# A change to a kernel

A Trainium2 kernel in Tile for eight cores. Each change is traced through the code before it is run; then its result is given, and at the end why.

## The inputs

From the reference program:

~~~python
kernel_name = 'mk_macaron_d1_jaxref_r8_10a83b'
~~~

The reference program's inputs, by name, type and shape, before any split over the cores:

~~~text
L0_attn_x: bfloat16 [16, 512, 128]
L0_attn_Wq: bfloat16 [128, 128]
L0_attn_bq: bfloat16 [128]
L0_attn_Wk: bfloat16 [128, 128]
L0_attn_bk: bfloat16 [128]
L0_attn_Wv: bfloat16 [128, 128]
L0_attn_bv: bfloat16 [128]
L0_attn_Wo: bfloat16 [128, 128]
L0_attn_bo: bfloat16 [128]
L0_attn_rel_emb: bfloat16 [511, 8]
L0_ffn_ln_gamma: bfloat16 [128]
L0_ffn_ln_beta: bfloat16 [128]
L0_ffn_router_w: bfloat16 [8, 128]
L0_ffn_gate_up_w: bfloat16 [8, 768, 128]
L0_ffn_down_w: bfloat16 [8, 128, 384]
L0_ffn_shared_gate_up_w: bfloat16 [256, 128]
L0_ffn_shared_down_w: bfloat16 [128, 128]
~~~

## The kernel

This version passes the check below.

~~~python
import numpy as np
from contextlib import ExitStack
import concourse.bass as bass
import concourse.tile as tile
from concourse import mybir
BF = mybir.dt.bfloat16
F32 = mybir.dt.float32
U32 = mybir.dt.uint32
AF = mybir.ActivationFunctionType
OP = mybir.AluOpType
AX = mybir.AxisListType
EPS = 1e-5
RS8 = float(1 / np.sqrt(8.0))
def input_shard_spec():
    return {"L0_attn_x": (("core_a", "core_b", "hbm"), None, None)}
def kernel(tc, ins, outs):
    nc = tc.nc
    out = outs[0]
    x_in = ins["L0_attn_x"]
    def const(name, arr, dt):
        return nc.inline_tensor(np.ascontiguousarray(arr.astype(mybir.dt.np(dt))), name=name)
    pi = np.arange(128)
    m8 = (((pi % 64) // 8)[:, None] == np.arange(8)[None, :]).astype(np.float32)
    c_f = const("c_f", np.concatenate([np.eye(128), m8, np.tile(np.arange(8.0), (128, 1))], 1), F32)
    oh = np.zeros((128, 8, 128), np.float32)
    for i in range(8):
        for d in range(8):
            for rho in range(2):
                oh[d, i, 64 * rho + 8 * i + d] = 1
    sw = np.zeros((128, 4, 128), np.float32)
    for t in range(4):
        for c in range(4):
            for d in range(8):
                sw[(4 * t + c) * 8 + d, t, 32 * c + d] = 1
    ss = np.zeros((128, 128), np.float32)
    for m in range(128):
        ss[32 * (m // 32) + 8, m] = 1
    tri = (pi[:, None] < pi[None, :]).astype(np.float32)
    c_e = const("c_e", np.concatenate([np.eye(128), tri, np.tile(np.arange(1.0, 65.0), (128, 1))], 1), BF)
    c_b = const("c_b", np.concatenate([oh.reshape(128, 1024), sw.reshape(128, 512), ss], 1), BF)
    with ExitStack() as st:
        cp = st.enter_context(tc.sbuf_pool(name="cp", bufs=1))
        wp = st.enter_context(tc.sbuf_pool(name="wp", bufs=3))
        pp = st.enter_context(tc.psum_pool(name="pp", bufs=3))
        pa2 = st.enter_context(tc.psum_pool(name="pa2", bufs=2))
        def ctile(shape, dt, name):
            return cp.tile(shape, dt, name=name)
        def aux(dt=F32, n=512):
            return pa2.tile([128, n], dt, name="aux")
        xs = ctile([128, 2, 4, 128], BF, "xs")
        cf = ctile([128, 144], F32, "cf")
        cb16 = ctile([128, 1664], BF, "cb16")
        vv_ = ctile([48, 128], BF, "vv_")
        brow = ctile([1, 128], BF, "brow")
        relr = ctile([128, 4, 8], BF, "relr")
        guT = ctile([128, 1, 6144], BF, "guT")
        dnT = ctile([128, 3, 1024], BF, "dnT")
        sguT = ctile([128, 1, 256], BF, "sguT")
        sdnT = ctile([128, 1, 128], BF, "sdnT")
        wq = ctile([128, 4, 128], BF, "wqkvo")
        nc.vector.memset(vv_[:], 0.0)
        nc.gpsimd.memset(relr[:], 0.0)
        for b in range(2):
            (nc.sync if b == 0 else nc.gpsimd).dma_start(out=xs[:, b].rearrange("p (h c) d -> p h c d", c=2), in_=x_in[b].rearrange("(h p c) d -> p h c d", h=2, c=2))
        nc.scalar.dma_start(out=cf[:], in_=c_f[:, :])
        ce = ctile([128, 320], BF, "ce")
        nc.scalar.dma_start(out=ce[:], in_=c_e[:, :])
        row = lambda n: ins[n][:].rearrange("(o d) -> o d", o=1)
        nc.scalar.dma_start(out=vv_[0:1, :], in_=row("L0_ffn_ln_gamma"))
        nc.scalar.dma_start(out=vv_[1:2, :], in_=row("L0_ffn_ln_beta"))
        nc.scalar.dma_start(out=vv_[2:10, :], in_=ins["L0_ffn_router_w"][:, :])
        nc.gpsimd.dma_start(out=vv_[10:11, :], in_=row("L0_attn_bv"))
        for w, n in enumerate(["L0_attn_bq", "L0_attn_bk"]):
            nc.gpsimd.dma_start(out=vv_[12 + 2 * w:14 + 2 * w, :].rearrange("g (r e) -> g r e", r=2),
                                in_=ins[n][:].rearrange("(g o e) -> g o e", g=2, o=1).to_broadcast([2, 2, 64]))
        nc.gpsimd.dma_start(out=vv_[32:48, :].rearrange("h (i d) -> h i d", d=8),
                            in_=ins["L0_attn_bq"][:].rearrange("(h o d) -> h o d", d=8, o=1).to_broadcast([16, 16, 8]))
        guw = ins["L0_ffn_gate_up_w"].rearrange("e f d -> (e f) d")
        nc.sync.dma_start_transpose(out=sguT[:], in_=ins["L0_ffn_shared_gate_up_w"][:, :])
        nc.sync.dma_start_transpose(out=sdnT[:], in_=ins["L0_ffn_shared_down_w"][:, :])
        for q in range(4):
            nc.sync.dma_start_transpose(out=guT[:, :, 1536 * q:1536 * q + 1536], in_=guw[1536 * q:1536 * q + 1536, :])
            if q == 0:
                nc.sync.dma_start_transpose(out=dnT[:], in_=ins["L0_ffn_down_w"].rearrange("e d f -> (e d) f"))
        rel = ins["L0_attn_rel_emb"]
        nc.sync.dma_start(out=cb16[:], in_=c_b[:, :])
        nc.sync.dma_start(out=brow[:], in_=row("L0_attn_bo"))
        nc.sync.dma_start(out=relr[:, 0:3, :], in_=rel[0:384, :].rearrange("(k p) d -> p k d", p=128))
        nc.sync.dma_start(out=relr[0:127, 3, :], in_=rel[384:511, :])
        for i, n in enumerate(["Wq", "Wk", "Wv", "Wo"]):
            nc.sync.dma_start_transpose(out=wq[:, i:i + 1, :], in_=ins["L0_attn_" + n][:, :])
        identf = cf[:, 0:128]
        m8f = cf[:, 128:136]
        iota8 = cf[:, 136:144]
        identb = ce[:, 0:128]
        tri_b = ce[:, 128:256]
        iota1 = ce[:, 256:320]
        flg = ctile([128, 4], F32, "flg")
        mhalf = ctile([128, 8], F32, "mhalf")
        nc.vector.memset(mhalf[:], -0.5)
        ones = ctile([1, 128], BF, "ones")
        nc.vector.memset(ones[:], 1.0)
        vps = aux(BF)
        nc.tensor.transpose(vps[:, 0:48], vv_[:], ce[0:48, 0:48])
        col = ctile([128, 48], F32, "col")
        nc.vector.tensor_copy(col[:], vps[:, 0:48])
        gam, bet, rT = col[:, 0:1], col[:, 1:2], col[:, 2:10]
        bkc = ctile([128, 2], F32, "bkc")
        nc.vector.tensor_scalar(out=bkc[:], in0=col[:, 14:16], scalar1=RS8, scalar2=None, op0=OP.mult)
        m8b = ctile([128, 8], BF, "m8b")
        nc.vector.tensor_copy(m8b[:], m8f)
        x1 = ctile([128, 2, 4, 128], F32, "x1")
        x2 = ctile([128, 2, 4, 128], F32, "x2")
        res = ctile([128, 2, 4, 128], BF, "res")
        T = ctile([128, 1016], BF, "T")
        crow = ctile([1, 128], BF, "crow")
        wqr = ctile([128, 16, 8, 8], BF, "wqr")
        woP = ctile([128, 4, 128], BF, "woP")
        va_ = [ctile([128, 4, 16, 32], BF, f"va{i}") for i in range(2)]
        for i in range(2):
            nc.vector.memset(va_[i][:], 0.0)
            nc.vector.memset(va_[i][:, :, :, 8:9], 1.0)
        def attn_setup():
            eps_ = aux(BF)
            for k in range(4):
                nc.tensor.transpose(eps_[0:8, 128 * k:128 * k + 128], relr[:, k, :], identb)
            ext = ctile([8, 1024], BF, "ext")
            nc.vector.tensor_copy(ext[:, 0:256], eps_[0:8, 255:511])
            nc.vector.tensor_copy(ext[:, 256:767], eps_[0:8, 0:511])
            nc.vector.tensor_copy(ext[:, 767:1024], ext[:, 766:767].to_broadcast([8, 257]))
            for s, n in ((0, 512), (512, 504)):
                tps = aux()
                for i in range(8):
                    nc.tensor.matmul(tps[:, 0:n], lhsT=cb16[0:8, 128 * i:128 * i + 128], rhs=ext[:, s + 7 - i:s + 7 - i + n], start=i == 0, stop=i == 7)
                nc.scalar.copy(out=T[:, s:s + n], in_=tps[:, 0:n])
            cps = aux()
            bvb = ctile([128, 1], BF, "bvb")
            nc.vector.tensor_copy(bvb[:], col[:, 10:11])
            nc.tensor.matmul(cps[0:1, 0:128], lhsT=bvb[:], rhs=wq[:, 3, :], start=True, stop=True)
            nc.vector.tensor_tensor(out=crow[:], in0=cps[0:1, 0:128], in1=brow[:], op=OP.add)
            nc.gpsimd.tensor_copy(out=wqr[:], in_=wq[:, 0, :].rearrange("p (h o d) -> p h o d", h=16, o=1).to_broadcast([128, 16, 8, 8]))
            wps = aux()
            for t in range(4):
                nc.tensor.matmul(wps[:, 128 * t:128 * t + 128], lhsT=cb16[:, 1024 + 128 * t:1152 + 128 * t], rhs=wq[:, 3, :], start=True, stop=True)
            nc.vector.tensor_copy(woP[:], wps[:].rearrange("p (t o) -> p t o", t=4))
        def stats(src, b):
            mv = wp.tile([128, 4, 2], F32, name="mv")
            for c in range(4):
                bs = wp.tile([128, 6], F32, name="bs")
                nc.vector.bn_stats(out=bs[:], in_=src[:, b, c, :])
                nc.vector.bn_aggr(out=mv[:, c, :], in_=bs[:])
            return mv
        def ffn_prep(src, b, k, st):
            mv = stats(src, b)
            vv = wp.tile([128, 4], F32, name="vv")
            nc.vector.tensor_scalar(out=vv[:], in0=mv[:, :, 1], scalar1=1.0 + EPS, scalar2=EPS * EPS, op0=OP.mult, op1=OP.add)
            rs = wp.tile([128, 4], F32, name="rs")
            nc.gpsimd.tensor_tensor(out=rs[:], in0=vv[:], in1=mhalf[:, 0:4], op=OP.pow)
            yield
            xn = wp.tile([128, 4, 128], F32, name="xn", bufs=1)
            for c in range(4):
                nc.vector.tensor_scalar(out=xn[:, c], in0=src[:, b, c, :], scalar1=mv[:, c, 0:1], scalar2=rs[:, c:c + 1], op0=OP.subtract, op1=OP.mult)
            xnb = wp.tile([128, 4, 128], BF, name="xnb", bufs=2)
            nc.gpsimd.tensor_copy(out=xnb[:], in_=xn[:])
            yield
            tps = aux()
            for c in range(4):
                nc.tensor.transpose(tps[:, 128 * c:128 * c + 128], xn[:, c], identf)
            nT = wp.tile([128, 512], F32, name="nT", bufs=1)
            nc.scalar.activation(out=nT[:], in_=tps[:], func=AF.Identity, scale=gam, bias=bet)
            nTb = wp.tile([128, 512], BF, name="nTb", bufs=2)
            nc.vector.tensor_scalar(out=nTb[:], in0=tps[:], scalar1=gam, scalar2=bet, op0=OP.mult, op1=OP.add)
            st["nTb"] = nTb
            yield
            lps = aux()
            for c in range(4):
                nc.tensor.matmul(lps[:, 8 * c:8 * c + 8], lhsT=nT[:, 128 * c:128 * c + 128], rhs=rT, start=True, stop=True)
            lg = wp.tile([128, 4, 8], F32, name="lg")
            nc.vector.tensor_copy(lg[:], lps[:, 0:32].rearrange("p (c e) -> p c e", c=4))
            mx = wp.tile([128, 4, 8], F32, name="mx")
            mi = wp.tile([128, 4, 8], U32, name="mi")
            for c in range(4):
                nc.vector.max(out=mx[:, c, :], in_=lg[:, c, :])
            sh = wp.tile([128, 4, 8], F32, name="sh")
            nc.gpsimd.tensor_tensor(out=sh[:], in0=mx[:], in1=mx[:, :, 0:1].to_broadcast([128, 4, 8]), op=OP.subtract)
            nc.scalar.activation(out=sh[:], in_=sh[:], func=AF.Tanh, scale=0.5)
            for c in range(4):
                nc.vector.max_index(out=mi[:, c, :], in_max=mx[:, c, :], in_values=lg[:, c, :])
            mif = wp.tile([128, 4, 2], F32, name="mif")
            nc.vector.tensor_copy(mif[:], mi[:, :, 0:2])
            ohk = wp.tile([128, 2, 8, 4], F32, name="oh")
            for k2 in range(2):
                nc.vector.tensor_tensor(out=ohk[:, k2], in0=iota8.rearrange("p (e o) -> p e o", o=1).to_broadcast([128, 8, 4]),
                                        in1=mif[:, :, k2].rearrange("p (o c) -> p o c", o=1).to_broadcast([128, 8, 4]), op=OP.is_equal)
            sel = wp.tile([128, 32], BF, name="sel")
            nc.vector.tensor_tensor(out=sel[:].rearrange("p (e c) -> p e c", c=4), in0=ohk[:, 0], in1=ohk[:, 1], op=OP.add)
            yield
            rps = aux()
            nc.tensor.matmul(rps[:, 0:32], lhsT=tri_b, rhs=sel[:], start=True, stop=True)
            q1 = wp.tile([128, 32], BF, name="q1")
            nc.vector.scalar_tensor_tensor(out=q1[:], in0=rps[:, 0:32], scalar=1.0, in1=sel[:], op0=OP.add, op1=OP.mult)
            D = wp.tile([128, 8, 4, 64], BF, name="D", bufs=1)
            nc.vector.tensor_tensor(out=D[:].rearrange("p e c s -> p (e c) s"), in0=iota1.rearrange("p (o s) -> p o s", o=1).to_broadcast([128, 32, 64]),
                                    in1=q1[:].rearrange("p (e o) -> p e o", o=1).to_broadcast([128, 32, 64]), op=OP.is_equal)
            nc.vector.tensor_reduce(out=flg[:, k:k + 1], in_=q1[:], axis=AX.X, op=OP.max)
            yield
            Xg = wp.tile([128, 8, 4, 64], BF, name="Xg", bufs=2)
            st["Xg"] = Xg
            for cp in range(2):
                dps = pp.tile([128, 1024], F32, name="S")
                for cc in range(2):
                    nc.tensor.matmul(dps[:, 512 * cc:512 * cc + 512], lhsT=xnb[:, 2 * cp + cc], rhs=D[:, :, 2 * cp + cc, :], start=True, stop=True)
                o_ = Xg[:, :, 2 * cp:2 * cp + 2, :].rearrange("p e c s -> p c e s")
                i_ = dps[:].rearrange("p (c e s) -> p c e s", c=2, e=8)
                if cp == 0:
                    nc.scalar.activation(out=o_, in_=i_, func=AF.Identity, scale=gam, bias=bet)
                else:
                    nc.vector.tensor_scalar(out=o_, in0=i_, scalar1=gam, scalar2=bet, op0=OP.mult, op1=OP.add)
            yield
            ex = wp.tile([128, 4, 8], F32, name="ex")
            nc.vector.tensor_scalar(out=ex[:], in0=sh[:], scalar1=-1.0, scalar2=1.0, op0=OP.mult, op1=OP.add)
            nc.vector.reciprocal(out=ex[:], in_=ex[:])
            nc.vector.scalar_tensor_tensor(out=ex[:], in0=sh[:], scalar=1.0, in1=ex[:], op0=OP.add, op1=OP.mult)
            zz = wp.tile([128, 4, 1], F32, name="zz")
            nc.vector.tensor_reduce(out=zz[:], in_=ex[:], axis=AX.X, op=OP.add)
            nc.vector.reciprocal(out=zz[:], in_=zz[:])
            p2 = wp.tile([128, 4], F32, name="p2")
            nc.vector.scalar_tensor_tensor(out=p2[:], in0=ex[:, :, 1], scalar=-1.0, in1=zz[:, :, 0], op0=OP.add, op1=OP.mult)
            nc.scalar.activation(out=p2[:], in_=p2[:], func=AF.Tanh, scale=-0.5)
            g = wp.tile([128, 2, 4], F32, name="g")
            for k2 in range(2):
                nc.vector.tensor_scalar(out=g[:, k2, :], in0=p2[:], scalar1=0.5 - k2, scalar2=0.5, op0=OP.mult, op1=OP.add)
            comb = wp.tile([128, 32], BF, name="comb")
            for k2 in range(2):
                nc.vector.tensor_tensor(out=ohk[:, k2], in0=ohk[:, k2], in1=g[:, k2, :].rearrange("p (o c) -> p o c", o=1).to_broadcast([128, 8, 4]), op=OP.mult)
            nc.vector.tensor_tensor(out=comb[:].rearrange("p (e c) -> p e c", c=4), in0=ohk[:, 0], in1=ohk[:, 1], op=OP.add)
            yield
            Dg = wp.tile([128, 8, 4, 64], BF, name="Dg", bufs=1)
            for q in range(4):
                nc.gpsimd.tensor_tensor(out=Dg[:, 2 * q:2 * q + 2].rearrange("p e c s -> p (e c) s"), in0=D[:, 2 * q:2 * q + 2].rearrange("p e c s -> p (e c) s"),
                                        in1=comb[:, 8 * q:8 * q + 8].rearrange("p (e o) -> p e o", o=1).to_broadcast([128, 8, 64]), op=OP.mult)
            st["Dg"] = Dg
            yield
        def ffn_main(src, dst, b, st):
            nTb, Xg = st["nTb"], st["Xg"]
            hs = {}
            Y = wp.tile([128, 8, 2, 128], BF, name="Y", bufs=1)
            yp = {}
            def gu(j):
                ps = pp.tile([128, 1024], F32, name="S")
                if j == 0:
                    nc.tensor.matmul(ps[:, 0:512], lhsT=sguT[:, 0, 0:128], rhs=nTb[:], start=True, stop=True)
                    nc.tensor.matmul(ps[:, 512:1024], lhsT=sguT[:, 0, 128:256], rhs=nTb[:], start=True, stop=True)
                else:
                    for half in range(2):
                        for i in range(2):
                            e, k = divmod(2 * (j - 1) + i, 3)
                            o = 768 * e + 384 * half + 128 * k
                            nc.tensor.matmul(ps[:, 512 * half + 256 * i:512 * half + 256 * i + 256], lhsT=guT[:, 0, o:o + 128],
                                             rhs=Xg[:, e].rearrange("p c s -> p (c s)"), start=i == 0, stop=i == 1, skip_group_check=True)
                sg = wp.tile([128, 512], BF, name="sg")
                nc.scalar.activation(out=sg[:], in_=ps[:, 0:512], func=AF.Silu)
                h = wp.tile([128, 512], BF, name="h", bufs=4)
                nc.vector.tensor_tensor(out=h[:], in0=sg[:], in1=ps[:, 512:1024], op=OP.mult)
                hs[j] = h
            def down(j):
                h = hs.pop(j)
                for i in range(2):
                    e, k = divmod(2 * (j - 1) + i, 3)
                    if e % 2 == 0 and k == 0:
                        yp[0] = aux()
                    for cp in range(2):
                        o = 256 * (e % 2) + 128 * cp
                        nc.tensor.matmul(yp[0][:, o:o + 128], lhsT=h[:, 256 * i + 128 * cp:256 * i + 128 * cp + 128], rhs=dnT[:, k, 128 * e:128 * e + 128],
                                         start=e % 2 == 0 and k == 0 and cp == 0, stop=k == 2, skip_group_check=True)
                    if e % 2 == 1 and k == 2:
                        o_ = Y[:, e - 1:e + 1].rearrange("p e c d -> p (e c d)")
                        nc.scalar.copy(out=o_, in_=yp[0][:])
            C = wp.tile([128, 8, 2, 128], BF, name="C", bufs=1)
            def ctrans(half):
                Dg = st["Dg"]
                cps = aux(BF, 1024)
                for i in range(8):
                    e, cp = 4 * half + i // 2, i % 2
                    nc.tensor.transpose(cps[:, 128 * i:128 * i + 128], Dg[:, e, 2 * cp:2 * cp + 2, :].rearrange("p c s -> p (c s)"), identb)
                nc.vector.tensor_copy(C[:, 4 * half:4 * half + 4].rearrange("p e c t -> p (e c t)"), cps[:])
            order = list(range(1, 13)) + [0]
            LAG = 2
            for n in range(len(order) + LAG):
                if n < len(order):
                    gu(order[n])
                if n >= LAG and order[n - LAG] != 0:
                    down(order[n - LAG])
                if n == 7:
                    ctrans(0)
                if n == 10:
                    ctrans(1)
                yield
            cmb = pp.tile([128, 1024], F32, name="S")
            for e in range(8):
                for cp in range(2):
                    for cc in range(2):
                        o = 512 * cc + 128 * cp
                        nc.tensor.matmul(cmb[:, o:o + 128], lhsT=C[64 * cc:64 * cc + 64, e, cp, :], rhs=Y[64 * cc:64 * cc + 64, e, cp, :],
                                         start=e == 0 and cp == 0, stop=False, skip_group_check=True)
            h = hs.pop(0)
            for c in range(4):
                o = 512 * (c % 2) + 128 * (c // 2)
                nc.tensor.matmul(cmb[:, o:o + 128], lhsT=h[:, 128 * c:128 * c + 128], rhs=sdnT[:, 0, :], start=False, stop=True, skip_group_check=True)
            for cc in range(2):
                nc.vector.scalar_tensor_tensor(out=dst[:, b].rearrange("p (q r) d -> p r q d", r=2)[:, cc], in0=cmb[:, 512 * cc:512 * cc + 256].rearrange("p (q d) -> p q d", d=128), scalar=0.5,
                                               in1=src[:, b].rearrange("p (q r) d -> p r q d", r=2)[:, cc], op0=OP.mult, op1=OP.add)
            yield
        def evac(on_act, out_, in_, bias, scale=None):
            if on_act:
                nc.scalar.activation(out=out_, in_=in_, func=AF.Identity, bias=bias, scale=1.0 if scale is None else scale)
            elif scale is None:
                nc.vector.tensor_scalar(out=out_, in0=in_, scalar1=bias, scalar2=None, op0=OP.add)
            else:
                nc.vector.tensor_scalar(out=out_, in0=in_, scalar1=scale, scalar2=bias, op0=OP.mult, op1=OP.add)
        def attn_prep(b, act, st):
            mv = stats(x1, b)
            vv = wp.tile([128, 4], F32, name="vv")
            nc.vector.tensor_scalar(out=vv[:], in0=mv[:, :, 1], scalar1=EPS, scalar2=None, op0=OP.add)
            rs = wp.tile([128, 4], F32, name="rs")
            nc.gpsimd.tensor_tensor(out=rs[:], in0=vv[:], in1=mhalf[:, 0:4], op=OP.pow)
            yield
            xn = wp.tile([128, 4, 128], BF, name="xnb", bufs=2)
            for c in range(4):
                nc.vector.tensor_scalar(out=xn[:, c], in0=x1[:, b, c, :], scalar1=mv[:, c, 0:1], scalar2=rs[:, c:c + 1], op0=OP.subtract, op1=OP.mult)
            yield
            xaT = wp.tile([128, 512], BF, name="xaT", bufs=2)
            tps = aux(BF)
            for c in range(4):
                nc.tensor.transpose(tps[:, 128 * c:128 * c + 128], xn[:, c], identb)
            nc.vector.tensor_copy(xaT[:].rearrange("d (h p c) -> d h c p", h=2, c=2), tps[:].rearrange("d (h c p) -> d h c p", h=2, c=2))
            xaP = xaT[:].rearrange("d (u r l) -> d r u l", r=2, l=32)
            yield
            va = va_[b]
            vps = aux()
            for rc in range(4):
                nc.tensor.matmul(vps[:, 128 * rc:128 * rc + 128], lhsT=xaT[:, 128 * rc:128 * rc + 128], rhs=wq[:, 2, :], start=True, stop=True)
            nc.vector.tensor_copy(va[:, :, :, 0:8], vps[:].rearrange("p (r h d) -> p r h d", r=4, h=16))
            yield
            KT = wp.tile([128, 2, 512], BF, name="KT", bufs=2)
            for hg in range(2):
                kps = aux()
                for rho in range(2):
                    nc.tensor.matmul(kps[64 * rho:64 * rho + 64, :], lhsT=wq[:, 1, 64 * hg:64 * hg + 64], rhs=xaT[:], start=True, stop=True)
                evac(act, KT[:, hg, :], kps[:], bkc[:, hg:hg + 1], RS8)
                yield
            QH = wp.tile([128, 2, 8, 8, 32], BF, name="QH", bufs=2)
            qps = aux()
            for hg in range(2):
                for rho in range(2):
                    nc.tensor.matmul(qps[64 * rho:64 * rho + 64, 256 * hg:256 * hg + 256], lhsT=wq[:, 0, 64 * hg:64 * hg + 64], rhs=xaP[:, rho], start=True, stop=True)
            q2 = wp.tile([128, 2, 8, 32], BF, name="q2", bufs=1)
            for hg in range(2):
                evac(act, q2[:, hg], qps[:, 256 * hg:256 * hg + 256].rearrange("p (u l) -> p u l", u=8), col[:, 12 + hg:13 + hg])
            yield
            for j in range(8):
                nc.vector.tensor_scalar(out=QH[:, :, :, j, :].rearrange("p g u l -> p (g u) l"), in0=q2[:].rearrange("p g u l -> p (g u) l"), scalar1=m8f[:, j:j + 1], scalar2=None, op0=OP.mult)
            yield
            QL = wp.tile([128, 32, 16, 8], BF, name="QL", bufs=2)
            mk = m8b[:].rearrange("p (o i) -> p o i", o=1)
            for hp in range(8):
                lp = aux()
                for hh in range(2):
                    h = 2 * hp + hh
                    for rho in range(2):
                        nc.tensor.matmul(lp[64 * rho:64 * rho + 64, 256 * hh:256 * hh + 256], lhsT=wqr[:, h].rearrange("p i d -> p (i d)"), rhs=xaP[:, rho], start=True, stop=True)
                for hh in range(2):
                    h = 2 * hp + hh
                    if act:
                        qh = wp.tile([128, 32, 8], BF, name="qh", bufs=4)
                        nc.scalar.activation(out=qh[:].rearrange("p g i -> p (g i)"), in_=lp[:, 256 * hh:256 * hh + 256], func=AF.Identity, bias=col[:, 32 + h:33 + h])
                        nc.gpsimd.tensor_tensor(out=QL[:, :, h, :], in0=qh[:], in1=mk.to_broadcast([128, 32, 8]), op=OP.mult)
                    else:
                        nc.vector.scalar_tensor_tensor(out=QL[:, :, h, :], in0=lp[:, 256 * hh:256 * hh + 256].rearrange("p (g i) -> p g i", i=8),
                                                       scalar=col[:, 32 + h:33 + h], in1=mk.to_broadcast([128, 32, 8]), op0=OP.add, op1=OP.mult)
                yield
            st.update(va=va, KT=KT, QH=QH, QL=QL)
        def scores(b, lh, st, ps_):
            KT, QH, QL = st["KT"], st["QH"], st["QL"]
            P = wp.tile([128, 4, 16, 256], BF, name="P", bufs=2)
            ps_["P"] = P
            for rc in range(4):
                for uu in range(4):
                    u = 4 * lh + uu
                    ps = pp.tile([128, 1024], F32, name="S")
                    for hg in range(2):
                        for rho in range(2):
                            nc.tensor.matmul(ps[:, 512 * rho + 256 * hg:512 * rho + 256 * hg + 256], lhsT=KT[64 * rho:64 * rho + 64, hg, 128 * rc:128 * rc + 128],
                                             rhs=QH[64 * rho:64 * rho + 64, hg, u].rearrange("p j l -> p (j l)"), start=hg == 0, stop=False, skip_group_check=True)
                    for lg in range(4):
                        for rho in range(2):
                            l0 = 64 * u + 32 * rho + 8 * lg
                            y0 = 128 * rc - l0 + 504
                            ov = ps[:, 512 * rho:512 * rho + 512].rearrange("p (h l) -> p h l", h=16)[:, :, 8 * lg:8 * lg + 8]
                            nc.tensor.matmul(ov, lhsT=T[64 * rho:64 * rho + 64, y0:y0 + 128],
                                             rhs=QL[64 * rho:64 * rho + 64, 4 * u + lg].rearrange("p h i -> p (h i)"), start=False, stop=lg == 3, skip_group_check=True)
                    nc.scalar.activation(out=P[:, rc, :, 64 * uu:64 * uu + 64].rearrange("p h (r l) -> p r h l", r=2),
                                         in_=ps[:].rearrange("p (r h l) -> p r h l", r=2, h=16), func=AF.Exp)
                    yield
        def post(b, lh, st, ps_):
            va, P = st["va"], ps_["P"]
            oU = wp.tile([128, 4, 256], BF, name="oU", bufs=1)
            for tp in range(2):
                av = aux()
                for t in range(2):
                    for rc in range(4):
                        for c in range(4):
                            nc.tensor.matmul(av[32 * c:32 * c + 32, 256 * t:256 * t + 256], lhsT=va[:, rc, 4 * (2 * tp + t) + c, :], rhs=P[:, rc, 4 * (2 * tp + t) + c, :],
                                             start=rc == 0 and t == 0, stop=rc == 3, skip_group_check=True)
                    if t == 0:
                        yield
                nc.vector.tensor_copy(oU[:, 2 * tp:2 * tp + 2, :], av[:].rearrange("p (t l) -> p t l", t=2))
                yield
            oT = wp.tile([128, 4, 256], BF, name="oT", bufs=1)
            for tp in range(2):
                sm = aux()
                nc.tensor.matmul(sm[:], lhsT=cb16[:, 1536:1664], rhs=oU[:, 2 * tp:2 * tp + 2, :].rearrange("p t l -> p (t l)"), start=True, stop=True)
                rcp = wp.tile([128, 512], F32, name="rcp", bufs=1)
                nc.vector.reciprocal(out=rcp[:], in_=sm[:])
                nc.vector.tensor_tensor(out=oT[:, 2 * tp:2 * tp + 2, :].rearrange("p t l -> p (t l)"), in0=oU[:, 2 * tp:2 * tp + 2, :].rearrange("p t l -> p (t l)"), in1=rcp[:], op=OP.mult)
            yield
            aps = aux()
            for c in range(2):
                for t in range(4):
                    nc.tensor.matmul(aps[:, 128 * c:128 * c + 128], lhsT=oT[:, t, :].rearrange("p (l c) -> p c l", c=2)[:, c, :], rhs=woP[:, t, :], start=t == 0 and c == 0, stop=False, skip_group_check=True)
                nc.tensor.matmul(aps[:, 128 * c:128 * c + 128], lhsT=ones[:], rhs=crow[:], start=False, stop=True, skip_group_check=True)
            nc.vector.tensor_tensor(out=x2[:, b, 2 * lh:2 * lh + 2].rearrange("p c d -> p (c d)"), in0=aps[:, 0:256], in1=x1[:, b, 2 * lh:2 * lh + 2].rearrange("p c d -> p (c d)"), op=OP.add)
            yield
        def setup_gen():
            attn_setup()
            yield
        def chain(*gs):
            for g in gs:
                yield from g
        def lazy(f, *a):
            yield from f(*a)
        def run(main, side=None, skip=0, every=1):
            n = 0
            for _ in main:
                n += 1
                if side is not None and n > skip and (n - skip) % every == 0:
                    next(side, None)
            if side is not None:
                for _ in side:
                    pass
        F = [dict() for _ in range(4)]
        A = [dict() for _ in range(2)]
        R = [[dict(), dict()] for _ in range(2)]
        run(ffn_prep(xs, 0, 0, F[0]))
        run(ffn_main(xs, x1, 0, F[0]), chain(ffn_prep(xs, 1, 1, F[1]), setup_gen()), 1)
        run(ffn_main(xs, x1, 1, F[1]), attn_prep(0, True, A[0]), 1)
        run(scores(0, 0, A[0], R[0][0]), attn_prep(1, False, A[1]), 1)
        run(scores(0, 1, A[0], R[0][1]), post(0, 0, A[0], R[0][0]), 1, 2)
        run(scores(1, 0, A[1], R[1][0]), chain(post(0, 1, A[0], R[0][1]), lazy(ffn_prep, x2, 0, 2, F[2])), 1)
        run(scores(1, 1, A[1], R[1][1]), post(1, 0, A[1], R[1][0]), 1, 2)
        run(ffn_main(x2, res, 0, F[2]), chain(post(1, 1, A[1], R[1][1]), lazy(ffn_prep, x2, 1, 3, F[3])), 1)
        run(ffn_main(x2, res, 1, F[3]))
        every = wp.tile([128, 8, 1024], BF, name="P", bufs=2)
        with tc.collective(replica_groups=[list(range(8))], shared_outs=[every[:]], sems=1) as cc:
            (recv,) = cc.sems
            cc.remote_dma_broadcast_einops(every[:], res[:].rearrange("p b c d -> p (b c d)"), remote_sem=recv, repeat="R p f -> S p R f")
            cc.wait_inc(recv, 16, acquire=[every[:]])
        for b in range(2):
            for h in range(2):
                eng = nc.sync if b == 0 else nc.scalar
                o_ = (2 * b + h) * 256
                eng.dma_start(out=out.rearrange("(r b) (h p c) d -> b h p r (c d)", b=2, h=2, c=2)[b, h], in_=every[:, :, o_:o_ + 256])
~~~

## The check

Each version is built for the chip and then run in the instruction-level simulator with its race detector on. The run must end, and the outputs must be finite and agree with the reference within bounds. A version can fail by a data race, a semaphore race, a deadlock, NaN or inf, wrong values, a read of memory that it has not written, or a refusal by the build. The simulator fills memory that was never written with NaN and refuses most reads of bytes that still belong to an earlier tile. Tile gives a tile its slot at its first write; tiles of one tag take their slots in the order in which the code first writes them, while other ready work may be reordered; a deadlock over slots is found when the kernel is built. The race detector takes semaphore waits and drains, with what follows from them, as order. Queue order serves between TensorE's matmuls and transposes, except in the row-tile case below; on another engine it does not order a compute instruction's write after an earlier compute instruction's read, whatever the distance. It also counts as data races, when nothing orders them, two engines on one PSUM bank and 32-partition quadrant, reads included; two matmuls from different row tiles of one tiling mode into one bank and quadrant; and two Pool instructions in which different Q7 cores both read or both write the same 16 partitions, the cores being counted from each operand's start partition. A wait on an engine's compute instruction covers its earlier compute instructions. Most reads of SBUF or PSUM bytes last written under another tensor's name are refused, padding included.

## Change 1, to the kernel above

~~~diff
--- before.py
+++ after.py
@@ -69,6 +69,11 @@
         nc.scalar.dma_start(out=vv_[0:1, :], in_=row("L0_ffn_ln_gamma"))
         nc.scalar.dma_start(out=vv_[1:2, :], in_=row("L0_ffn_ln_beta"))
         nc.scalar.dma_start(out=vv_[2:10, :], in_=ins["L0_ffn_router_w"][:, :])
+        rel = ins["L0_attn_rel_emb"]
+        nc.scalar.dma_start(out=relr[:, 0:3, :], in_=rel[0:384, :].rearrange("(k p) d -> p k d", p=128))
+        nc.scalar.dma_start(out=relr[0:127, 3, :], in_=rel[384:511, :])
+        nc.scalar.dma_start(out=cb16[:], in_=c_b[:, :])
+        nc.scalar.dma_start(out=brow[:], in_=row("L0_attn_bo"))
         nc.gpsimd.dma_start(out=vv_[10:11, :], in_=row("L0_attn_bv"))
         for w, n in enumerate(["L0_attn_bq", "L0_attn_bk"]):
             nc.gpsimd.dma_start(out=vv_[12 + 2 * w:14 + 2 * w, :].rearrange("g (r e) -> g r e", r=2),
@@ -82,11 +87,6 @@
             nc.sync.dma_start_transpose(out=guT[:, :, 1536 * q:1536 * q + 1536], in_=guw[1536 * q:1536 * q + 1536, :])
             if q == 0:
                 nc.sync.dma_start_transpose(out=dnT[:], in_=ins["L0_ffn_down_w"].rearrange("e d f -> (e d) f"))
-        rel = ins["L0_attn_rel_emb"]
-        nc.sync.dma_start(out=cb16[:], in_=c_b[:, :])
-        nc.sync.dma_start(out=brow[:], in_=row("L0_attn_bo"))
-        nc.sync.dma_start(out=relr[:, 0:3, :], in_=rel[0:384, :].rearrange("(k p) d -> p k d", p=128))
-        nc.sync.dma_start(out=relr[0:127, 3, :], in_=rel[384:511, :])
         for i, n in enumerate(["Wq", "Wk", "Wv", "Wo"]):
             nc.sync.dma_start_transpose(out=wq[:, i:i + 1, :], in_=ins["L0_attn_" + n][:, :])
         identf = cf[:, 0:128]
@@ -120,19 +120,23 @@
         for i in range(2):
             nc.vector.memset(va_[i][:], 0.0)
             nc.vector.memset(va_[i][:, :, :, 8:9], 1.0)
-        def attn_setup():
+        def setup_t():
             eps_ = aux(BF)
             for k in range(4):
                 nc.tensor.transpose(eps_[0:8, 128 * k:128 * k + 128], relr[:, k, :], identb)
+            yield
             ext = ctile([8, 1024], BF, "ext")
             nc.vector.tensor_copy(ext[:, 0:256], eps_[0:8, 255:511])
             nc.vector.tensor_copy(ext[:, 256:767], eps_[0:8, 0:511])
             nc.vector.tensor_copy(ext[:, 767:1024], ext[:, 766:767].to_broadcast([8, 257]))
+            yield
             for s, n in ((0, 512), (512, 504)):
                 tps = aux()
                 for i in range(8):
                     nc.tensor.matmul(tps[:, 0:n], lhsT=cb16[0:8, 128 * i:128 * i + 128], rhs=ext[:, s + 7 - i:s + 7 - i + n], start=i == 0, stop=i == 7)
-                nc.scalar.copy(out=T[:, s:s + n], in_=tps[:, 0:n])
+                nc.vector.tensor_copy(T[:, s:s + n], tps[:, 0:n])
+                yield
+        def setup_w():
             cps = aux()
             bvb = ctile([128, 1], BF, "bvb")
             nc.vector.tensor_copy(bvb[:], col[:, 10:11])
@@ -143,103 +147,116 @@
             for t in range(4):
                 nc.tensor.matmul(wps[:, 128 * t:128 * t + 128], lhsT=cb16[:, 1024 + 128 * t:1152 + 128 * t], rhs=wq[:, 3, :], start=True, stop=True)
             nc.vector.tensor_copy(woP[:], wps[:].rearrange("p (t o) -> p t o", t=4))
-        def stats(src, b):
-            mv = wp.tile([128, 4, 2], F32, name="mv")
-            for c in range(4):
+            yield
+        def stats(src, b, cs=(0, 1, 2, 3)):
+            mv = wp.tile([128, len(cs), 2], F32, name="mv")
+            for i, c in enumerate(cs):
                 bs = wp.tile([128, 6], F32, name="bs")
                 nc.vector.bn_stats(out=bs[:], in_=src[:, b, c, :])
-                nc.vector.bn_aggr(out=mv[:, c, :], in_=bs[:])
+                nc.vector.bn_aggr(out=mv[:, i, :], in_=bs[:])
             return mv
-        def ffn_prep(src, b, k, st):
-            mv = stats(src, b)
-            vv = wp.tile([128, 4], F32, name="vv")
+        def ffn_prep(src, b, k, st, cps, act=(True, True)):
+            nk = 2 * len(cps)
+            cs = [2 * cp + cc for cp in cps for cc in range(2)]
+            N = 128 * nk
+            if "Xg" not in st:
+                st["nTb"] = wp.tile([128, 512], BF, name="nTb", bufs=2)
+                st["Xg"] = wp.tile([128, 8, 4, 64], BF, name="Xg", bufs=2)
+                st["C"] = wp.tile([128, 8, 2, 128], BF, name="C", bufs=2)
+            nTb, Xg, C = st["nTb"], st["Xg"], st["C"]
+            mv = stats(src, b, cs)
+            vv = wp.tile([128, nk], F32, name="vv")
             nc.vector.tensor_scalar(out=vv[:], in0=mv[:, :, 1], scalar1=1.0 + EPS, scalar2=EPS * EPS, op0=OP.mult, op1=OP.add)
-            rs = wp.tile([128, 4], F32, name="rs")
-            nc.gpsimd.tensor_tensor(out=rs[:], in0=vv[:], in1=mhalf[:, 0:4], op=OP.pow)
-            yield
-            xn = wp.tile([128, 4, 128], F32, name="xn", bufs=1)
-            for c in range(4):
-                nc.vector.tensor_scalar(out=xn[:, c], in0=src[:, b, c, :], scalar1=mv[:, c, 0:1], scalar2=rs[:, c:c + 1], op0=OP.subtract, op1=OP.mult)
-            xnb = wp.tile([128, 4, 128], BF, name="xnb", bufs=2)
+            rs = wp.tile([128, nk], F32, name="rs")
+            nc.gpsimd.tensor_tensor(out=rs[:], in0=vv[:], in1=mhalf[:, 0:nk], op=OP.pow)
+            yield
+            xn = wp.tile([128, nk, 128], F32, name="xn", bufs=2)
+            for i, c in enumerate(cs):
+                nc.vector.tensor_scalar(out=xn[:, i], in0=src[:, b, c, :], scalar1=mv[:, i, 0:1], scalar2=rs[:, i:i + 1], op0=OP.subtract, op1=OP.mult)
+            xnb = wp.tile([128, nk, 128], BF, name="xnb", bufs=2)
             nc.gpsimd.tensor_copy(out=xnb[:], in_=xn[:])
             yield
             tps = aux()
-            for c in range(4):
-                nc.tensor.transpose(tps[:, 128 * c:128 * c + 128], xn[:, c], identf)
-            nT = wp.tile([128, 512], F32, name="nT", bufs=1)
-            nc.scalar.activation(out=nT[:], in_=tps[:], func=AF.Identity, scale=gam, bias=bet)
-            nTb = wp.tile([128, 512], BF, name="nTb", bufs=2)
-            nc.vector.tensor_scalar(out=nTb[:], in0=tps[:], scalar1=gam, scalar2=bet, op0=OP.mult, op1=OP.add)
-            st["nTb"] = nTb
+            for i in range(nk):
+                nc.tensor.transpose(tps[:, 128 * i:128 * i + 128], xn[:, i], identf)
+            nT = wp.tile([128, N], F32, name="nT", bufs=1)
+            evac(act[0], nT[:], tps[:, 0:N], bet, gam)
+            nc.vector.tensor_scalar(out=nTb[:, 256 * cps[0]:256 * cps[0] + N], in0=tps[:, 0:N], scalar1=gam, scalar2=bet, op0=OP.mult, op1=OP.add)
             yield
             lps = aux()
-            for c in range(4):
-                nc.tensor.matmul(lps[:, 8 * c:8 * c + 8], lhsT=nT[:, 128 * c:128 * c + 128], rhs=rT, start=True, stop=True)
-            lg = wp.tile([128, 4, 8], F32, name="lg")
-            nc.vector.tensor_copy(lg[:], lps[:, 0:32].rearrange("p (c e) -> p c e", c=4))
-            mx = wp.tile([128, 4, 8], F32, name="mx")
-            mi = wp.tile([128, 4, 8], U32, name="mi")
-            for c in range(4):
-                nc.vector.max(out=mx[:, c, :], in_=lg[:, c, :])
-            sh = wp.tile([128, 4, 8], F32, name="sh")
-            nc.gpsimd.tensor_tensor(out=sh[:], in0=mx[:], in1=mx[:, :, 0:1].to_broadcast([128, 4, 8]), op=OP.subtract)
+            for i in range(nk):
+                nc.tensor.matmul(lps[:, 8 * i:8 * i + 8], lhsT=nT[:, 128 * i:128 * i + 128], rhs=rT, start=True, stop=True)
+            lg = wp.tile([128, nk, 8], F32, name="lg")
+            nc.vector.tensor_copy(lg[:], lps[:, 0:8 * nk].rearrange("p (c e) -> p c e", c=nk))
+            mx = wp.tile([128, nk, 8], F32, name="mx")
+            mi = wp.tile([128, nk, 8], U32, name="mi")
+            for i in range(nk):
+                nc.vector.max(out=mx[:, i, :], in_=lg[:, i, :])
+            for i in range(nk):
+                nc.vector.max_index(out=mi[:, i, :], in_max=mx[:, i, :], in_values=lg[:, i, :])
+            mif = wp.tile([128, nk, 2], F32, name="mif")
+            nc.vector.tensor_copy(mif[:], mi[:, :, 0:2])
+            ohk = wp.tile([128, 2, 8, nk], F32, name="oh")
+            for k2 in range(2):
+                nc.vector.tensor_tensor(out=ohk[:, k2], in0=iota8.rearrange("p (e o) -> p e o", o=1).to_broadcast([128, 8, nk]),
+                                        in1=mif[:, :, k2].rearrange("p (o c) -> p o c", o=1).to_broadcast([128, 8, nk]), op=OP.is_equal)
+            sel = wp.tile([128, 8 * nk], BF, name="sel")
+            nc.vector.tensor_tensor(out=sel[:].rearrange("p (e c) -> p e c", c=nk), in0=ohk[:, 0], in1=ohk[:, 1], op=OP.add)
+            yield
+            rps = aux()
+            nc.tensor.matmul(rps[:, 0:8 * nk], lhsT=tri_b, rhs=sel[:], start=True, stop=True)
+            q1 = wp.tile([128, 8 * nk], BF, name="q1")
+            nc.vector.scalar_tensor_tensor(out=q1[:], in0=rps[:, 0:8 * nk], scalar=1.0, in1=sel[:], op0=OP.add, op1=OP.mult)
+            D = []
+            for n, cp in enumerate(cps):
+                d = wp.tile([128, 8, 2, 64], BF, name="D", bufs=4)
+                D.append(d)
+                nc.vector.tensor_tensor(out=d[:], in0=iota1.rearrange("p (o q s) -> p o q s", o=1, q=1).to_broadcast([128, 8, 2, 64]),
+                                        in1=q1[:].rearrange("p (e c o) -> p e c o", c=nk, o=1)[:, :, 2 * n:2 * n + 2].to_broadcast([128, 8, 2, 64]), op=OP.is_equal)
+            nc.vector.tensor_reduce(out=flg[:, k:k + 1], in_=q1[:], axis=AX.X, op=OP.max)
+            sh = wp.tile([128, nk, 8], F32, name="sh")
+            nc.gpsimd.tensor_tensor(out=sh[:], in0=mx[:], in1=mx[:, :, 0:1].to_broadcast([128, nk, 8]), op=OP.subtract)
             nc.scalar.activation(out=sh[:], in_=sh[:], func=AF.Tanh, scale=0.5)
-            for c in range(4):
-                nc.vector.max_index(out=mi[:, c, :], in_max=mx[:, c, :], in_values=lg[:, c, :])
-            mif = wp.tile([128, 4, 2], F32, name="mif")
-            nc.vector.tensor_copy(mif[:], mi[:, :, 0:2])
-            ohk = wp.tile([128, 2, 8, 4], F32, name="oh")
-            for k2 in range(2):
-                nc.vector.tensor_tensor(out=ohk[:, k2], in0=iota8.rearrange("p (e o) -> p e o", o=1).to_broadcast([128, 8, 4]),
-                                        in1=mif[:, :, k2].rearrange("p (o c) -> p o c", o=1).to_broadcast([128, 8, 4]), op=OP.is_equal)
-            sel = wp.tile([128, 32], BF, name="sel")
-            nc.vector.tensor_tensor(out=sel[:].rearrange("p (e c) -> p e c", c=4), in0=ohk[:, 0], in1=ohk[:, 1], op=OP.add)
-            yield
-            rps = aux()
-            nc.tensor.matmul(rps[:, 0:32], lhsT=tri_b, rhs=sel[:], start=True, stop=True)
-            q1 = wp.tile([128, 32], BF, name="q1")
-            nc.vector.scalar_tensor_tensor(out=q1[:], in0=rps[:, 0:32], scalar=1.0, in1=sel[:], op0=OP.add, op1=OP.mult)
-            D = wp.tile([128, 8, 4, 64], BF, name="D", bufs=1)
-            nc.vector.tensor_tensor(out=D[:].rearrange("p e c s -> p (e c) s"), in0=iota1.rearrange("p (o s) -> p o s", o=1).to_broadcast([128, 32, 64]),
-                                    in1=q1[:].rearrange("p (e o) -> p e o", o=1).to_broadcast([128, 32, 64]), op=OP.is_equal)
-            nc.vector.tensor_reduce(out=flg[:, k:k + 1], in_=q1[:], axis=AX.X, op=OP.max)
-            yield
-            Xg = wp.tile([128, 8, 4, 64], BF, name="Xg", bufs=2)
-            st["Xg"] = Xg
-            for cp in range(2):
+            yield
+            for n, cp in enumerate(cps):
                 dps = pp.tile([128, 1024], F32, name="S")
                 for cc in range(2):
-                    nc.tensor.matmul(dps[:, 512 * cc:512 * cc + 512], lhsT=xnb[:, 2 * cp + cc], rhs=D[:, :, 2 * cp + cc, :], start=True, stop=True)
+                    nc.tensor.matmul(dps[:, 512 * cc:512 * cc + 512], lhsT=xnb[:, 2 * n + cc], rhs=D[n][:, :, cc, :], start=True, stop=True)
                 o_ = Xg[:, :, 2 * cp:2 * cp + 2, :].rearrange("p e c s -> p c e s")
                 i_ = dps[:].rearrange("p (c e s) -> p c e s", c=2, e=8)
-                if cp == 0:
-                    nc.scalar.activation(out=o_, in_=i_, func=AF.Identity, scale=gam, bias=bet)
-                else:
-                    nc.vector.tensor_scalar(out=o_, in0=i_, scalar1=gam, scalar2=bet, op0=OP.mult, op1=OP.add)
-            yield
-            ex = wp.tile([128, 4, 8], F32, name="ex")
+                evac(act[1] and n == 0, o_, i_, bet, gam)
+            yield
+            ex = wp.tile([128, nk, 8], F32, name="ex")
             nc.vector.tensor_scalar(out=ex[:], in0=sh[:], scalar1=-1.0, scalar2=1.0, op0=OP.mult, op1=OP.add)
             nc.vector.reciprocal(out=ex[:], in_=ex[:])
             nc.vector.scalar_tensor_tensor(out=ex[:], in0=sh[:], scalar=1.0, in1=ex[:], op0=OP.add, op1=OP.mult)
-            zz = wp.tile([128, 4, 1], F32, name="zz")
+            zz = wp.tile([128, nk, 1], F32, name="zz")
             nc.vector.tensor_reduce(out=zz[:], in_=ex[:], axis=AX.X, op=OP.add)
             nc.vector.reciprocal(out=zz[:], in_=zz[:])
-            p2 = wp.tile([128, 4], F32, name="p2")
+            p2 = wp.tile([128, nk], F32, name="p2")
             nc.vector.scalar_tensor_tensor(out=p2[:], in0=ex[:, :, 1], scalar=-1.0, in1=zz[:, :, 0], op0=OP.add, op1=OP.mult)
             nc.scalar.activation(out=p2[:], in_=p2[:], func=AF.Tanh, scale=-0.5)
-            g = wp.tile([128, 2, 4], F32, name="g")
+            yield
+            g = wp.tile([128, 2, nk], F32, name="g")
             for k2 in range(2):
                 nc.vector.tensor_scalar(out=g[:, k2, :], in0=p2[:], scalar1=0.5 - k2, scalar2=0.5, op0=OP.mult, op1=OP.add)
-            comb = wp.tile([128, 32], BF, name="comb")
+            comb = wp.tile([128, 8 * nk], BF, name="comb")
             for k2 in range(2):
-                nc.vector.tensor_tensor(out=ohk[:, k2], in0=ohk[:, k2], in1=g[:, k2, :].rearrange("p (o c) -> p o c", o=1).to_broadcast([128, 8, 4]), op=OP.mult)
-            nc.vector.tensor_tensor(out=comb[:].rearrange("p (e c) -> p e c", c=4), in0=ohk[:, 0], in1=ohk[:, 1], op=OP.add)
-            yield
-            Dg = wp.tile([128, 8, 4, 64], BF, name="Dg", bufs=1)
-            for q in range(4):
-                nc.gpsimd.tensor_tensor(out=Dg[:, 2 * q:2 * q + 2].rearrange("p e c s -> p (e c) s"), in0=D[:, 2 * q:2 * q + 2].rearrange("p e c s -> p (e c) s"),
-                                        in1=comb[:, 8 * q:8 * q + 8].rearrange("p (e o) -> p e o", o=1).to_broadcast([128, 8, 64]), op=OP.mult)
-            st["Dg"] = Dg
+                nc.gpsimd.tensor_tensor(out=ohk[:, k2], in0=ohk[:, k2], in1=g[:, k2, :].rearrange("p (o c) -> p o c", o=1).to_broadcast([128, 8, nk]), op=OP.mult)
+            nc.gpsimd.tensor_tensor(out=comb[:].rearrange("p (e c) -> p e c", c=nk), in0=ohk[:, 0], in1=ohk[:, 1], op=OP.add)
+            for n, cp in enumerate(cps):
+                for q in range(2):
+                    nc.gpsimd.tensor_tensor(out=D[n][:, 4 * q:4 * q + 4], in0=D[n][:, 4 * q:4 * q + 4],
+                                            in1=comb[:].rearrange("p (e c o) -> p e c o", c=nk, o=1)[:, 4 * q:4 * q + 4, 2 * n:2 * n + 2].to_broadcast([128, 4, 2, 64]), op=OP.mult)
+            yield
+            yield
+            for n, cp in enumerate(cps):
+                yield
+                yield
+                cps_ = aux(BF, 1024)
+                for e in range(8):
+                    nc.tensor.transpose(cps_[:, 128 * e:128 * e + 128], D[n][:, e].rearrange("p c s -> p (c s)"), identb)
+                nc.vector.tensor_copy(C[:, :, cp, :], cps_[:].rearrange("p (e t) -> p e t", e=8))
             yield
         def ffn_main(src, dst, b, st):
             nTb, Xg = st["nTb"], st["Xg"]
@@ -276,14 +293,7 @@
                     if e % 2 == 1 and k == 2:
                         o_ = Y[:, e - 1:e + 1].rearrange("p e c d -> p (e c d)")
                         nc.scalar.copy(out=o_, in_=yp[0][:])
-            C = wp.tile([128, 8, 2, 128], BF, name="C", bufs=1)
-            def ctrans(half):
-                Dg = st["Dg"]
-                cps = aux(BF, 1024)
-                for i in range(8):
-                    e, cp = 4 * half + i // 2, i % 2
-                    nc.tensor.transpose(cps[:, 128 * i:128 * i + 128], Dg[:, e, 2 * cp:2 * cp + 2, :].rearrange("p c s -> p (c s)"), identb)
-                nc.vector.tensor_copy(C[:, 4 * half:4 * half + 4].rearrange("p e c t -> p (e c t)"), cps[:])
+            C = st["C"]
             order = list(range(1, 13)) + [0]
             LAG = 2
             for n in range(len(order) + LAG):
@@ -291,10 +301,6 @@
                     gu(order[n])
                 if n >= LAG and order[n - LAG] != 0:
                     down(order[n - LAG])
-                if n == 7:
-                    ctrans(0)
-                if n == 10:
-                    ctrans(1)
                 yield
             cmb = pp.tile([128, 1024], F32, name="S")
             for e in range(8):
@@ -431,34 +437,40 @@
                 nc.tensor.matmul(aps[:, 128 * c:128 * c + 128], lhsT=ones[:], rhs=crow[:], start=False, stop=True, skip_group_check=True)
             nc.vector.tensor_tensor(out=x2[:, b, 2 * lh:2 * lh + 2].rearrange("p c d -> p (c d)"), in0=aps[:, 0:256], in1=x1[:, b, 2 * lh:2 * lh + 2].rearrange("p c d -> p (c d)"), op=OP.add)
             yield
-        def setup_gen():
-            attn_setup()
-            yield
         def chain(*gs):
             for g in gs:
                 yield from g
         def lazy(f, *a):
             yield from f(*a)
-        def run(main, side=None, skip=0, every=1):
+        def run(main, *sides):
             n = 0
             for _ in main:
                 n += 1
-                if side is not None and n > skip and (n - skip) % every == 0:
-                    next(side, None)
-            if side is not None:
-                for _ in side:
+                for g, first, per, cnt in sides:
+                    if n >= first and (n - first) % per == 0:
+                        for _ in range(cnt):
+                            next(g, None)
+            for g, *_ in sides:
+                for _ in g:
                     pass
         F = [dict() for _ in range(4)]
         A = [dict() for _ in range(2)]
         R = [[dict(), dict()] for _ in range(2)]
-        run(ffn_prep(xs, 0, 0, F[0]))
-        run(ffn_main(xs, x1, 0, F[0]), chain(ffn_prep(xs, 1, 1, F[1]), setup_gen()), 1)
-        run(ffn_main(xs, x1, 1, F[1]), attn_prep(0, True, A[0]), 1)
-        run(scores(0, 0, A[0], R[0][0]), attn_prep(1, False, A[1]), 1)
-        run(scores(0, 1, A[0], R[0][1]), post(0, 0, A[0], R[0][0]), 1, 2)
-        run(scores(1, 0, A[1], R[1][0]), chain(post(0, 1, A[0], R[0][1]), lazy(ffn_prep, x2, 0, 2, F[2])), 1)
-        run(scores(1, 1, A[1], R[1][1]), post(1, 0, A[1], R[1][0]), 1, 2)
-        run(ffn_main(x2, res, 0, F[2]), chain(post(1, 1, A[1], R[1][1]), lazy(ffn_prep, x2, 1, 3, F[3])), 1)
+        ALL, L0, L1 = (0, 1), (0,), (1,)
+        NO = (False, False)
+        run(ffn_prep(xs, 0, 0, F[0], ALL), (ffn_prep(xs, 1, 1, F[1], ALL, (True, False)), 2, 1, 1), (setup_t(), 5, 1, 1))
+        run(ffn_main(xs, x1, 0, F[0]), (setup_w(), 3, 1, 1))
+        run(ffn_main(xs, x1, 1, F[1]), (attn_prep(0, True, A[0]), 1, 1, 2))
+        S_ = [(0, 0), (0, 1), (1, 0), (1, 1)]
+        run(chain(*[scores(b, l, A[b], R[b][l]) for b, l in S_]),
+            (lazy(attn_prep, 1, False, A[1]), 1, 1, 1),
+            (lazy(post, 0, 0, A[0], R[0][0]), 18, 2, 1),
+            (lazy(ffn_prep, x2, 0, 2, F[2], L0, NO), 33, 2, 1),
+            (lazy(post, 0, 1, A[0], R[0][1]), 34, 2, 1),
+            (lazy(post, 1, 0, A[1], R[1][0]), 50, 2, 1),
+            (lazy(ffn_prep, x2, 0, 2, F[2], L1, NO), 47, 1, 1),
+            )
+        run(ffn_main(x2, res, 0, F[2]), (chain(lazy(post, 1, 1, A[1], R[1][1]), lazy(ffn_prep, x2, 1, 3, F[3], ALL, (True, True))), 1, 1, 2))
         run(ffn_main(x2, res, 1, F[3]))
         every = wp.tile([128, 8, 1024], BF, name="P", bufs=2)
         with tc.collective(replica_groups=[list(range(8))], shared_outs=[every[:]], sems=1) as cc:
~~~

### Trace

1. Hunks in order.
- DMA block: the `relr`, `cb16` and `brow` loads move from `nc.sync` to `nc.scalar`. The transposes stay on sync.
- `attn_setup` becomes the generators `setup_t` (`eps_`, `ext`, `T`, now evacuated by VectorE) and `setup_w` (`crow`, `wqr`, `woP`).
- `stats` takes a list of chunks.
- `ffn_prep` takes `cps` and `act`. `Xg`, `nTb` and `C` are stored in `st`. `xn` goes to `bufs=2`, `D` becomes half-size tiles with `bufs=4`, `Dg` disappears, and `C` goes from `bufs=1` to `bufs=2`. The `C` transposes move here.
- `ffn_main` loses `ctrans` and takes `C = st["C"]`.
- `run` takes several sides as (generator, first, period, count), and the four score calls become one chain of 64 steps.

2. Moved DMAs. `relr` is cleared by `nc.gpsimd.memset(relr[:], 0.0)` before the loads in program order, and Tile tracks that write-after-write. Every `dma_start_transpose` is still on `nc.sync`, so there is one transposing stream. The Trainium skill's DMA page warns about two such streams, and none is created here.

3. `setup_t`. Does `eps_` held over a yield exhaust the two `aux` slots? At n=5 it is written. At n=6 the main prep and the side prep each write and consume their `aux` tiles before yielding, then `ext` reads `eps_`. One slot is always free, so no cycle forms. `T` columns 0:512 and 512:1016 are both written, by `nc.vector.tensor_copy(T[:, s:s + n], tps[:, 0:n])`, before the first `scores`.

4. `ffn_prep` arithmetic with `nk=4`: `cs=[0,1,2,3]`, N=512, and the `nTb` slice is 0:512. With L1: `cs=[2,3]`, N=256, and the slice is 256:512. Rank is per chunk, because `tri_b` multiplies `sel` per column, so splitting the chunks leaves the ranks equal. `q1` viewed as `p e c o` with `c=nk` matches the layout of `sel`. `D[n][:, :, cc, :]` is [128, 8, 64], which gives 512 columns in one bank. The transpose of `D[n][:, e]` gives rows (c s), the rows that `C[64 * cc:64 * cc + 64, e, cp, :]` expects. Values agree.

5. In-place `D`. GpSimd multiplies `D[n]` at prep step 8, while the `dps` matmuls read it at step 6. The read comes first in code order, so Tile orders the write after it. All the new GpSimd operands (`ohk`, `g`, `comb`, `D`) are SBUF and start at partition 0, so each Q7 core touches only its own partitions. No PSUM operand reaches GpSimd.

6. Schedule of the 64-step run.
- `attn_prep(1)`: 16 yields at n=1..16, and `st.update` at the 17th call, n=17. `scores(1, 0)` begins at n=33, so its dictionary is filled.
- `post(0,0)`: 18, 20, ..., 28; `x2[:, 0, 0:2]` is written at 28. The L0 prep starts at 33.
- `post(0,1)`: 34..44, writing `x2[:, 0, 2:4]` at 44. The L1 prep starts at 47.
- `post(1,0)`: 50..60. No two posts overlap, so at most one `av` is held.

7. `P` slots. The tile of (1,0) is first written at n=33. The tile of (0,0) has its last read at n=24, in the fourth call of its post. The tile of (1,1) starts at n=49, and (0,1) is last read at n=40. No slot cycle.

8. Other tags. `nT` has one slot: F[0] reads it at main n=4, and F[1] first writes it later in the same n=4, its third call. L0 uses it at 37 and 39, and L1 at 49 and 50. `xnb`: L0 is written at 35 and read at 43; L1 starts after that. `D` with four slots holds two from each of F[0] and F[1], then is reused after their transposes. `Xg`, `nTb` and `C` each follow F[0], F[1], F[2], F[3]; F[0]'s reads end before the scores run. In the final overlapped FFN, post calls come in pairs, so `av` is released within one main step. No deadlock is visible.

9. PSUM space: `S` is 3 × 4 KiB = 6 banks and `aux` 2 banks, 8 in all, unchanged.

10. SBUF space. Growth is `C` +4096 bytes and `xn` +2048 bytes. `D` goes from 4096 to 4 × 2048 = 8192, which cancels the 4096 of `Dg`. Net growth is 6144 bytes per partition, so the total has to be formed.

Pool `cp`, padded to 32 bytes: xs 2048, cf 576, cb16 3328, vv_ 256, brow 256, relr 64, guT 12288, dnT 6144, sguT 512, sdnT 256, wq 1024 make 26752. ce 640, flg 32, mhalf 32, ones 256, col 192, bkc 32, m8b 32 bring 27968. x1 4096, x2 4096, res 2048, T 2048, crow 256, wqr 2048, woP 1024, va 8192, ext 2048, bvb 32 bring 53856.

Pool `wp`, large tags: P 2 × 32768 = 65536; xn 4096; xnb 2048; nT 2048; nTb 2048; D 8192; Xg 8192; sg 3072; h 4096; Y 4096; C 8192; xaT 2048; KT 4096; QH 16384; q2 1024; QL 16384; qh 2048; oU, oT and rcp 6144. The sum is 159744.

Small tags with three slots: mv, bs, vv, rs, mif, zz, p2, g at 32 each (256); lg, mx, mi, sh, ex at 128 each (640); oh 256; sel, q1, comb at 64 each (192). That is 1344 × 3 = 4032.

Total: 53856 + 159744 + 4032 = 217632 bytes. Before the change: 217632 − 6144 = 211488 bytes.

11. The limit. The Trainium skill's SBUF page gives 224 KiB active, less 16 KiB of DMA-descriptor scratch, about 208 KiB = 212992 bytes. The old version fits with 1504 bytes left. The new one is over by 4640 bytes. Could a tag have vanished to offset it? Only `Dg` did, and it is already counted. Could two tags share bytes? Both pools are entered on one `ExitStack` and live to the end, and without `offset=` slots are shared only within a tag. `every` reuses tag `P` at 16384 bytes, below that tag's maximum, and adds nothing. The scratch is in use, since GpSimd issues DMAs. The excess stands.

12. Weighing. Order, slots, PSUM and arithmetic all close. The one finding is the space: the second `C` slot and second `xn` slot take a kernel with about 1.5 KiB to spare past 208 KiB, and this would be met at build, before anything runs. The remaining doubt is whether the builder's usable size is exactly that figure. The forecast is a refusal by the build for lack of SBUF.

Verdict before the run: the build refuses it (chance of passing: 27 in 100).

### Result

The version was refused by the build.

~~~text
ValueError: Not enough space for pool "wp" with 159.9375 kb per partition, max_allocated=0 in MemoryType.SB. There was 155.25 kb per partition left
Pool allocated at kernel.py:53
~~~

## Trying a fix

Steps 10 and 11 already found this fault. Their `wp` sum of 163776 bytes is the message's 159.9375 kb, and 155.25 kb remained beside it. A repair must free 4800 bytes, while both `C` slots stay for the overlapping preparations.

~~~diff
--- before.py
+++ after.py
@@ -171,5 +171,5 @@
             nc.gpsimd.tensor_tensor(out=rs[:], in0=vv[:], in1=mhalf[:, 0:nk], op=OP.pow)
             yield
-            xn = wp.tile([128, nk, 128], F32, name="xn", bufs=2)
+            xn = wp.tile([128, nk, 128], F32, name="xn", bufs=1)
             for i, c in enumerate(cs):
                 nc.vector.tensor_scalar(out=xn[:, i], in0=src[:, b, c, :], scalar1=mv[:, i, 0:1], scalar2=rs[:, i:i + 1], op0=OP.subtract, op1=OP.mult)
@@ -379,5 +379,5 @@
                     h = 2 * hp + hh
                     if act:
-                        qh = wp.tile([128, 32, 8], BF, name="qh", bufs=4)
+                        qh = wp.tile([128, 32, 8], BF, name="qh", bufs=2)
                         nc.scalar.activation(out=qh[:].rearrange("p g i -> p (g i)"), in_=lp[:, 256 * hh:256 * hh + 256], func=AF.Identity, bias=col[:, 32 + h:33 + h])
                         nc.gpsimd.tensor_tensor(out=QL[:, :, h, :], in0=qh[:], in1=mk.to_broadcast([128, 32, 8]), op=OP.mult)
@@ -427,5 +427,5 @@
                 sm = aux()
                 nc.tensor.matmul(sm[:], lhsT=cb16[:, 1536:1664], rhs=oU[:, 2 * tp:2 * tp + 2, :].rearrange("p t l -> p (t l)"), start=True, stop=True)
-                rcp = wp.tile([128, 512], F32, name="rcp", bufs=1)
+                rcp = wp.tile([128, 512], F32, name="nT", bufs=1)
                 nc.vector.reciprocal(out=rcp[:], in_=sm[:])
                 nc.vector.tensor_tensor(out=oT[:, 2 * tp:2 * tp + 2, :].rearrange("p t l -> p (t l)"), in0=oU[:, 2 * tp:2 * tp + 2, :].rearrange("p t l -> p (t l)"), in1=rcp[:], op=OP.mult)
~~~

One `xn` slot saves 2048 bytes, two fewer `qh` slots save 1024, and `rcp` in the `nT` slot saves 2048: 5120 against 4800. F[1] writes `xn` after F[0]'s transposes in code. `nT` is read at 39 and 50, while `rcp` comes at 42 and 58, so the shared slot forms no cycle. The remaining risk is a race or slot deadlock in the new schedule that the space refusal hid. Chance of passing: 83 in 100.

The patched version passed the check.

The run confirms that 5120 freed bytes cover the missing 4800, leaving 320, and that no hidden race or deadlock shows; the patched version was not run on a chip. The patch cures the fault. It gives up the change's second `xn` slot, two `qh` slots of overlap, and `rcp`'s own slot, so `nT` and `rcp` now wait for each other. No edit was tested alone. By the code `h` has at most three tiles live at once, so `bufs=3` should also serve and free 1024 bytes; that was not run.

## Why change 1 failed

Each pool reserves, for every tag, its padded largest tile times its slots, and both SBUF pools live to the end, so their sums must fit together.

The change adds 6144 bytes to `wp`: 4096 for the second `C` slot and 2048 for the second `xn` slot. The four half-size `D` tiles only absorb the removed `Dg`, and the L0 and L1 halves of `ffn_prep` save nothing in a tag's slot size. Before the change the two pools fitted with only 1344 bytes to spare.

On a chip. The build refuses this version, so no program exists and nothing reaches a chip.

The trace in hindsight. The forecast was right. Steps 10 and 11 decided it.

Step 11 is slightly false: "over by 4640 bytes" should be 4800, and "1504 bytes left" should be 1344. The message's 158976 plus the 53856 of `cp` makes 212832, which is 160 bytes below the 212992 taken from the Trainium skill's SBUF page; the printed lines do not account for the 160. Step 12 repeats the spare as "about 1.5 KiB".

Step 3 is false in "the main prep and the side prep each write and consume their `aux` tiles": at n=6 the main prep's segment writes only `S` tiles in PSUM. The conclusion stands.

The result settles the doubt over the usable size. The order findings could not be tested in the refused version; the patched version passed with the same schedule, but with its own slots for `xn`, `qh` and `rcp`.

To carry over. When a change raises `bufs` or adds a slot in a kernel near the SBUF limit, total every tag as padded largest tile times slots, add the other pools, and leave a margin, since the space left may be a little under the 208 KiB that the Trainium skill gives.
